# A change to a kernel

A Trainium2 kernel in raw Bass. Each change is traced through the code before it is run; then its result is given, and at the end why.

## The inputs

The reference program's inputs, by name, type and shape:

~~~text
x: float32 [6250, 256]
src: int32 [200000]
dst: int32 [200000]
L0_gnn_W: float32 [256, 256]
L0_gnn_att: float32 [1, 4, 128]
L0_gnn_b: float32 [256]
L0_mix_Wq: float32 [256, 8, 256]
L0_mix_bq: float32 [8, 256]
L0_mix_Wk: float32 [256, 8, 256]
L0_mix_bk: float32 [8, 256]
L0_mix_Wv: float32 [256, 8, 256]
L0_mix_bv: float32 [8, 256]
L0_mix_Wo: float32 [8, 256, 256]
L0_mix_bo: float32 [256]
L0_mix_proj: float32 [256, 256]
L0_mix_W1: float32 [256, 256]
L0_mix_bias1: float32 [256]
L0_mix_W2: float32 [256, 256]
L0_mix_bias2: float32 [256]
L0_mix_g1: float32 [256]
L0_mix_beta1: float32 [256]
L0_mix_g2: float32 [256]
L0_mix_beta2: float32 [256]
L0_ffn_gate_w: float32 [256, 8]
L0_ffn_gate_b: float32 [8]
L0_ffn_w1: float32 [8, 256, 1024]
L0_ffn_b1: float32 [8, 1024]
L0_ffn_w2: float32 [8, 1024, 256]
L0_ffn_b2: float32 [8, 256]
~~~

## The kernel

This version passes the check below. Parts that the changes do not touch are left out, as marked.

~~~python
import math
from contextlib import ExitStack, contextmanager
import concourse.bass as bass
from concourse import mybir
F32, I32 = mybir.dt.float32, mybir.dt.int32
F16, BF16 = mybir.dt.float16, mybir.dt.bfloat16
ALU, ACT, AX = mybir.AluOpType, mybir.ActivationFunctionType, mybir.AxisListType
ds = bass.ds
N, D, E = 6250, 256, 200000
P = 125
NT = N // P
GH, GD = 4, 64
H, M = 8, 256
NE, F = 8, 1024
# ... lines 15 to 19 left out
ROWW = D + GH
SR = 400
# ... lines 22 to 28 stand in the diff
def steps(engine, n, step):
    with engine.Fori(0, n // step) as i:
        yield i * step
def gps_layer(nc, x, src, dst, gW, gatt, gb, Wq, bq, Wk, bk, Wv, bv, Wo, bo, proj, W1, bias1, W2, bias2,
              g1, beta1, g2, beta2, gate_w, gate_b, w1, b1, w2, b2, out):
    ctx = ExitStack()
    with ctx:
        def sb(name, shape, dt=F32):
            return ctx.enter_context(nc.sbuf_tensor(name, shape, dt))
        def sem(name):
            return ctx.enter_context(nc.semaphore(name))
        def scratch(name, shape, dt=F32):
# ... lines 41 to 55 stand in the diff
        spare = sb("spare", [P, 2])
# ... lines 57 to 71 stand in the diff
        a_off = [0]
        def cut(shape, dt=F32, parts=128, at=None):
            n = math.prod(shape) * (2 if dt in (F16, BF16) else 4)
            o = a_off[0] if at is None else at
            a_off[0] = o + -(-n // 4)
            assert a_off[0] <= 9720, a_off[0]
            v = arena[0:parts, o:o + -(-n // 4)]
            if dt != F32:
                v = v.bitcast(dt)
            if len(shape) == 2:
                v = v.rearrange("p (a b) -> p a b", b=shape[1])
            if len(shape) == 3:
                v = v.rearrange("p (a b c) -> p a b c", b=shape[1], c=shape[2])
            if len(shape) == 4:
                v = v.rearrange("p (a b c d) -> p a b c d", b=shape[1], c=shape[2], d=shape[3])
            return v
        a_off[0] = 0
# ... lines 89 to 96 left out
        tat_at = a_off[0]
        tat = cut([CH * 2, D], F32, P)
        mx = cut([2 * GH], F32, P)
        mxa = cut([2 * GH], F32, P)
        firsts = cut([NS], F32, P + 1)
        first1 = arena[0:1, tat_at:tat_at + NS].bitcast(I32)
        first1f = arena[0:1, tat_at + NS:tat_at + 2 * NS]
        dq = cut([NT], F32, P + 1)
        cnt1 = cut([NT], F32, P + 1)
# ... lines 106 to 119 stand in the diff
        bmat = cut([2, D])
        wbase = a_off[0]
# ... lines 122 to 134 left out
        a_off[0] = wbase
# ... lines 136 to 143 left out
        bdram = scratch("mix_wv_wo", [H, 128, 2 * D])
        a_off[0] = 0
        tst = cut([NT, 6], F32, P)
        tln = [cut([NT], F32, P) for _ in range(8)]
        slot_out = cut([NT], I32, P)
# ... lines 149 to 172 stand in the diff
        xfs = [xc[k][:, 0, :] for k in (0, 1)]
# ... lines 174 to 180 stand in the diff
        xs = [cut([D], F32, P) for _ in range(CH)]
        oslot = [cut([1], I32, P) for _ in range(CH)]
        assert a_off[0] < fbase
        a_off[0] = tail
# ... lines 185 to 195 left out
        a_off[0] = tail
        yg = [cut([CH, D], F32, P) for _ in (0, 1)]
        msk = [cut([CH, D], I32, P) for _ in (0, 1)]
        fill = [cut([D], F32, P) for _ in range(3)]
# ... lines 200 to 203 left out
        def s(name):
            if name in kept:
                return kept[name]
# ... lines 207 to 213 stand in the diff
                nc.gpsimd.sem_clear(handle)
# ... lines 215 to 217 left out
        def hold(e, name, value, who="pool"):
            e.wait_ge(s(name), value)
            e.sem_inc(s(who + "_passed"), 1)
        xv = x.rearrange("(t p) d -> p t d", p=P)
        def less(t, n):
            return max(t - n, 0) if isinstance(t, int) else t + -n
        def pipeline(e, stages, n=NT, un=2):
            lag = max(a for a, _ in stages)
            ramp = lag + un - 1
            rounds = (n - ramp) // un
            for t in range(ramp):
                for a, step in stages:
                    if t >= a:
                        step((t - a) % un, (t - a) // un, t - a)
            with e.Fori(0, rounds) as i:
                for u in range(un):
                    for a, step in stages:
                        o = ramp + u - a
                        step(o % un, i + o // un, i * un + o)
            for t in range(ramp + un * rounds, n + lag):
                for a, step in stages:
                    if t - a < n:
                        step((t - a) % un, (t - a) // un, t - a)
        with nc.Block() as block:
# ... lines 242 to 247 stand in the diff
                av = gatt.rearrange("o h (s d) -> o s h d", s=2)
# ... lines 249 to 259 stand in the diff
                    sp.wait_ge(s("g_ready"), t + CH)
                    sp.dma_start(tv[:, ds(t, CH), 0:D], acc[:, ds(t, CH), :]).then_inc(s("table_in"), 16)
                sp.wait_ge(s("gacc_zero"), 1)
                for c in range(NE * CB * D // (P * 8 * D)):
                    sp.dma_start(ebuf[0:NE * CB, :].rearrange("(c p r) d -> c p (r d)", p=P, r=8)[c], gacc[:, :, :, :].rearrange("p a b c -> p (a b c)")[:, 0:8 * D]).then_inc(s("ebuf_zero"), 16)
# ... lines 265 to 267 left out
            def _(pool):
# ... lines 269 to 272 left out
                pool.memset(ident[:, :], 0.0).then_inc(s("id0"), 1)
                pool.wait_ge(s("id0"), 1)
                pool.affine_select(out=ident[:, :], in_=ident[:, :], compare_op=ALU.not_equal, fill=1.0, base=0,
                                   pattern=[[-1, 128]], channel_multiplier=1).then_inc(s("ident_ready"), 1)
# ... lines 277 to 290 stand in the diff
                        pool.wait_ge(s("rows_counted"), t)
                        pool.tensor_copy(rslot[k], ri[:, ds(t + k, 1)]).then_inc(s("rslot_ready"), 1)
                        hold(pool, "rslot_ready", t + (k + 1))
                        pool.indirect_dma_start(out=drow[:, k, :], out_offset=None, in_=dst.rearrange("(a b) -> a b", b=SR),
# ... lines 295 to 303 stand in the diff
                v.tensor_copy(first1f, first1).then_inc(s("first1f_ready"), 1)
# ... lines 305 to 342 left out
                v.scalar_tensor_tensor(gwf, bank[6][:, None, 0:D].broadcast_to([128, 2, D]), -1.0 / D, gwf, ALU.mult, ALU.add).then_inc(s("gwc"), 1)
                v.wait_ge(s("gwc"), 1)
# ... lines 345 to 351 stand in the diff
                    v.wait_ge(s("xn"), t + CH)
                    xn = acc[:, ds(t, CH), :]
                    hi, lo = (xa[k][:, ds(t, CH), 0:D] for k in (0, 1))
# ... lines 355 to 363 stand in the diff
                            v.wait_ge(s("cnt2"), t + (k - 1))
                        else:
                            v.wait_ge(s("cnt2"), t)
                        v.tensor_scalar(junk[:, k % 2, 0:SR], drow[:, k, :], dq[:, ds(t + k, 1)], 0.0, ALU.is_lt, ALU.add,
# ... lines 368 to 373 stand in the diff
                    v.scalar_tensor_tensor(lk, ht, 0.2, ht, ALU.mult, ALU.max).then_inc(s("leaky"), CH)
                    v.wait_ge(s("leaky"), t + CH)
                    t4 = tat.rearrange("p (c s) d -> p c s d", s=2)
# ... lines 377 to 394 stand in the diff
                v.wait_ge(s("mxd"), 5)
# ... lines 396 to 426 stand in the diff
# ... lines 427 to 429 left out
                with steps(a, NT, 2) as t:
                    for k in (0, 1):
                        a.wait_ge(s("xt_ps"), t + (k + 1))
                        a.activation(xt[:, ds(t + k, 1), :, 0:P].rearrange("p t j n -> p (t j) n"),
# ... lines 434 to 441 stand in the diff
                pe.wait_ge(s("ones_ready"), 2)
                pe.matmul(bank[7][0:P + 1, 0:NS], ones[0:1, 0:P + 1], first1f, start=True, stop=True).then_inc(s("firsts_bcast"), 1)
# ... lines 444 to 472 left out
                pe.transpose(bank[7][0:NT, 0:P + 1], offf, ident[0:P + 1, 0:P + 1]).then_inc(s("off_t"), 1)
# ... lines 474 to 567 stand in the diff
            def _(v):
                with v.Fori(0, H) as h:
                    for m in range(3):
                        v.wait_ge(s("wsum_ps"), h * 3 + (m + 1))
                        v.scalar_tensor_tensor(wraw[:, m], bank[m][:, None, 0:D].broadcast_to([128, 2, D]), -1.0 / D, wraw[:, m], ALU.mult, ALU.add).then_inc(s("wcen"), 1)
# ... lines 573 to 679 left out
                def out1(k, i, g):
# ... lines 681 to 684 left out
                    at = acc[:, ds(t, 2), :]
# ... lines 686 to 692 left out
                def add_ffn(k, i, g):
                    v.wait_ge(s("ffn_ps"), g + 1)
                    at = acc[:, ds(g * 2, 2), :]
# ... lines 696 to 707 left out
                with v.Fori(0, NT // CH // 2) as i:
                    for k in (0, 1):
                        t, c = i * 2 * CH + k * CH, i * 2 + k
                        for j in range(CH):
                            at = acc[:, ds(t + j, 1), :]
                            v.tensor_scalar(at, at, mean[:, ds(t + j, 1)], rstd[:, ds(t + j, 1)], ALU.subtract, ALU.mult).then_inc(s("mix_norm"), 1)
                        at = acc[:, ds(t, CH), :]
                        v.wait_ge(s("mix_norm"), t + CH)
                        v.tensor_tensor(at, at, g2b[:, None, :].broadcast_to([P, CH, D]), ALU.mult).then_inc(s("mix_g"), 1)
                        v.wait_ge(s(f"xc2_in{k}"), i * 16 + 16)
                        v.tensor_tensor(xc[k], xc[k], beta2b[:, None, :].broadcast_to([P, CH, D]), ALU.add).then_inc(s("mix_g"), 1)
                        v.wait_ge(s("mix_g"), c * 2 + 2)
# ... lines 720 to 749 stand in the diff
                    v.wait_ge(s("xf_turned"), less(t, 1))
                    v.tensor_scalar(xfs[k], acc[:, ds(t, 1), :].rearrange("p t d -> p (t d)"), mean[:, ds(t, 1)], rstd[:, ds(t, 1)], ALU.subtract, ALU.mult).then_inc(s("xf_ready"), 1)
                def logits(k, i, t):
                    v.wait_ge(s("lg_ps"), t + 1)
                    v.tensor_tensor(lg[:, ds(t, 1), :].rearrange("p t e -> p (t e)"), bank[2 + k][0:P, 0:NE], gateb, ALU.add).then_inc(s("logits"), 1)
# ... lines 755 to 898 left out
            def _(pe):
# ... lines 900 to 1018 left out
                def gate_logits(k, i, t):
                    pe.wait_ge(s("xft_ready"), t + 1)
                    pe.wait_ge(s("logits"), t)
                    for dh in (0, 1):
                        mm = pe.matmul(bank[2 + k][0:P, 0:NE], xft[k][:, dh, :], gate[:, dh, :], start=(dh == 0), stop=(dh == 1))
# ... lines 1024 to 1032 stand in the diff
            def _(sp):
                for k in range(CH):
                    sp.wait_ge(s(f"scattered{k}"), 16 * (NT // CH))
# ... lines 1036 to 1181 left out
~~~

## The check

Each version is built for the chip and then run in the instruction-level simulator with its race detector on. The run must end, and the outputs must be finite and agree with the reference within bounds. A version can fail by a data race, a semaphore race, a deadlock, NaN or inf, wrong values, a read of memory that it has not written, or a refusal by the build. The simulator fills memory that was never written with NaN and refuses most reads of bytes that still belong to an earlier tile.

## Change 1, to the kernel above

~~~diff
--- before.py
+++ after.py
@@ -22,7 +22,9 @@
 NS = E // SR
 WIN, BLK = 64, 4
 WB = WIN // BLK
-SHIFT = 36.0
+SHIFT = 32.0
+NBK = 64
+NSB = -(-NBK * NT // 512)
 CH = 5
 LCH = 10
 @contextmanager
@@ -41,15 +43,15 @@
             return nc.dram_tensor(name, shape, dt, kind="Internal").ap()
         table = scratch("gather_table", [N + 1, ROWW])
         srcpad = scratch("src_padded", [E + WIN], I32)
-        sums = scratch("neighbour_sums", [NT, P, BLK * ROWW])
+        by_degree = scratch("nodes_by_degree", [N, 2], I32)
+        sums = scratch("neighbour_sums", [N, ROWW])
         acc = sb("acc", [P, NT, D])
         xa_full = [sb(f"xa{i}", [128, NT, D + 2], F16) for i in (0, 1)]
         xa = [full[0:P] for full in xa_full]
-        xt = sb("xt", [128, NT, 4, 128], F16)
+        xt = xt_all = sb("xt", [128, NT, 4, 128], F16)
         mean = sb("mean", [P, NT])
         rstd = sb("rstd", [P, NT])
         wf = sb("wf", [P, NT, 2 * GH])
-        wsum = sb("wsum", [P, NT, BLK, GH])
         ident = sb("ident", [128, 128])
         identh = sb("identh", [128, 128], F16)
         ones = sb("ones", [128, 128])
@@ -57,15 +59,14 @@
         nones = sb("nones", [1, 128])
         bank = [ctx.enter_context(nc.psum_tensor(f"bank{i}", [128, 512], F32)) for i in range(8)]
         gacc = sb("gacc", [P, 2, BLK, ROWW])
-        offi = sb("offi", [P + 1, NT], I32)
-        deg = sb("deg", [P, NT])
-        nblk = sb("nblk", [1, 5, NT], I32)
-        woff = sb("woff", [P, 1], I32)
-        wrem = sb("wrem", [P, 1])
-        widx = sb("widx", [P, WIN], I32)
-        wmask = sb("wmask", [P, WIN])
-        wval = sb("wval", [P, WIN])
-        gidx = sb("gidx", [P, WIN], I32)
+        rank = sb("rank", [P, NT], I32)
+        perm = sb("perm", [P, NT, 2], I32)
+        nblk = sb("nblk", [1, 4, NT], I32)
+        woff = [sb(f"woff{k}", [P, 1], I32) for k in (0, 1)]
+        wrem = [sb(f"wrem{k}", [P, 1]) for k in (0, 1)]
+        widx = [sb(f"widx{k}", [P, WIN], I32) for k in (0, 1)]
+        wmask = sb("wmask", [P, WIN], I32)
+        gidx = [sb(f"gidx{k}", [P, WIN], I32) for k in (0, 1)]
         kpos = sb("kpos", [P, WIN])
         zrow = sb("zrow", [1, ROWW])
         arena = sb("arena", [128, 9720])
@@ -106,14 +107,31 @@
         cnt2 = cut([NT], F32, P + 1)
         offf = cut([NT], F32, P + 1)
         ri = cut([NT], I32, P + 1)
+        junk_at = a_off[0]
         junk = cut([2, 512], F16, P + 1)
         rslot = [cut([1], I32, P + 1) for _ in range(CH)]
+        drow_at = a_off[0]
         drow = cut([CH, SR], I32, P + 1)
+        srcs = arena[0:P, drow_at:drow_at + E // P].bitcast(I32)
         offT = cut([P + 1], F32, NT)
         degT = cut([P], F32, NT)
         mxd = cut([4], F32, NT)
-        nrow = arena[0:1, tat_at:tat_at + 4 * NT].rearrange("p (a b) -> p a b", b=NT)
-        nsum = arena[0:1, tat_at + 4 * NT:tat_at + 6 * NT].rearrange("p (a b) -> p a b", b=NT)
+        lk_at = tat_at - CH * D
+        tot = arena[0:P, lk_at:lk_at + NBK * NT].rearrange("p (b t) -> p b t", t=NT)
+        tri = arena[0:P, junk_at:junk_at + P]
+        trih = arena[0:P, junk_at + 126:junk_at + 190].bitcast(BF16)[:, 0:P]
+        onesh = arena[0:P, junk_at + 190:junk_at + 254].bitcast(BF16)[:, 0:P]
+        bids_i = arena[0:P, junk_at + 254:junk_at + 254 + NBK].bitcast(I32)
+        bids = arena[0:P, junk_at + 320:junk_at + 320 + NBK]
+        oh = arena[0:P, drow_at:drow_at + NBK * NT // 2].bitcast(BF16).rearrange("p (b t) -> p b t", t=NT)
+        o = drow_at + NBK * NT // 2
+        nrow = arena[0:1, o:o + 4 * NT].rearrange("p (a b) -> p a b", b=NT)
+        nsum = arena[0:1, o + 4 * NT:o + 6 * NT].rearrange("p (a b) -> p a b", b=NT)
+        entry = arena[0:P, o + 6 * NT:o + 8 * NT].bitcast(I32).rearrange("p (t a) -> p t a", a=2)
+        bucket = cnt1[0:P]
+        degs = arena[0:P, tat_at + 2000:tat_at + 2000 + NT]
+        pslot = [arena[0:P, tat_at + 2050 + 15 * c:tat_at + 2055 + 15 * c].bitcast(I32) for c in (0, 1)]
+        eslot = [arena[0:P, tat_at + 2055 + 15 * c:tat_at + 2065 + 15 * c].bitcast(I32).rearrange("p (t a) -> p t a", a=2) for c in (0, 1)]
         mxi = cut([2], I32, NT)
         a_off[0] = 0
         wc = [cut([2, 2, 2 * D], F16) for _ in (0, 1)]
@@ -149,24 +167,28 @@
         slot_in = cut([NT], I32, P)
         pk = cut([NT], F32, P)
         b1t = cut([NE, F // 128])
+        gate = cut([2, NE])
+        gateb = cut([NE], F32, P)
         tail = a_off[0]
         g1b, beta1b, g2b, beta2b, bias2b, gnnb = (cut([D], F32, P) for _ in range(6))
         W1s, W2s = (cut([2, D]) for _ in (0, 1))
         b1r = cut([128], F32, 2)
         bias1t = cut([2])
-        gate = cut([2, NE])
-        gateb = cut([NE], F32, P)
         xc = [cut([CH, D], F32, P) for _ in (0, 1)]
         fbase = a_off[0]
         ot = [cut([2, 2 * P]) for _ in (0, 1)]
         ht = [cut([2, 2 * P]) for _ in (0, 1)]
         a_off[0] = fbase
-        nsum_in = [cut([BLK * ROWW], F32, P) for _ in (0, 1)]
-        gn = [cut([D], F32, P) for _ in (0, 1)]
-        fz = cut([NT, GH], F32, P)
+        a_off[0] = tail
+        gs = [cut([CH, ROWW], F32, P) for _ in (0, 1)]
+        own = [cut([CH, ROWW], F32, P) for _ in (0, 1)]
+        gslot = [cut([CH], I32, P) for _ in (0, 1)]
+        zw = cut([NT, GH], F32, P)
         zpart = cut([GH], F32, P)
         zall = cut([GH], F32, P)
-        wfs = arena[0:P, fbase:fbase + NT * BLK * GH].rearrange("p (t b h) -> p t b h", b=BLK, h=GH)
+        assert a_off[0] < fbase + 500
+        a_off[0] = fbase + 500
+        scaled = xt_all[:, :, :, :].rearrange("p t j n -> p (t j n)").bitcast(F32)[0:P].rearrange("p (t d) -> p t d", d=D)
         lg = cut([NT, NE], F32, P)
         xft = [arena[:, fbase + k * 250:fbase + k * 250 + 250].rearrange("p (a b) -> p a b", a=2) for k in (0, 1)]
         o1 = [xc[k][:, 0:2, :] for k in (0, 1)]
@@ -174,7 +196,7 @@
         a_off[0] = tail
         rmax, rsum, rinv, ridx, rpos, rkept, rdump, rslot_o, rtmp = (cut([NT], F32, P) for _ in range(9))
         rex, roh, rtot, rscan, rall = (cut([NT, NE], F32, P) for _ in range(5))
-        tri = cut([P], F32, P)
+        upper = cut([P], F32, P)
         down = cut([NE], F32, P)
         downi = cut([NE], I32, P)
         node = cut([NT], I32, P)
@@ -207,7 +229,7 @@
             if name not in S:
                 S[name] = nc.alloc_semaphore(name)
             return S[name]
-        for name in [f"row_in{k}" for k in range(CH)] + ["widx_in"] + [f"added{j}" for j in range(BLK)] + [f"scattered{k}" for k in range(CH)] + ["yg_in0", "yg_in1"]:
+        for name in [f"row_in{k}" for k in range(CH)] + ["widx_in", "more_in", "entries_out0", "entries_out1", "gs_in0", "gs_in1"] + [f"added{j}" for j in range(BLK)] + [f"scattered{k}" for k in range(CH)] + ["yg_in0", "yg_in1"]:
             kept[name] = sem(name)
         def next_part():
             for handle in S.values():
@@ -242,6 +264,7 @@
             @block.sync
             def _(sp):
                 sp.dma_start(first1, dst.rearrange("(a b) -> a b", b=SR)[:, 0:1].rearrange("a b -> b a"), allow_slow_non_contiguous=True).then_inc(s("firsts_in"), 16)
+                sp.dma_start(srcs, src.rearrange("(p b) -> p b", p=P)).then_inc(s("src_in"), 16)
                 for c in range(NT // LCH):
                     sp.dma_start(acc[:, c * LCH:(c + 1) * LCH, :], xv[:, c * LCH:(c + 1) * LCH, :]).then_inc(s(f"x_in{c}"), 16)
                 sp.dma_start(gwf, gW.rearrange("(a p) n -> p a n", p=128)).then_inc(s("gw_in"), 16)
@@ -249,11 +272,12 @@
                 for k in (0, 1):
                     sp.dma_start(attb[:, k, :].rearrange("p (h d) -> p h d", d=GD),
                                  av[:, k].broadcast_to([P, GH, GD])).then_inc(s("att_in"), 16)
-                sp.dma_start(srcpad[0:E].rearrange("(a b) -> a b", a=16), src.rearrange("(a b) -> a b", a=16)).then_inc(s("src_in"), 16)
+                sp.wait_ge(s("src_plus"), 1)
+                sp.dma_start(srcpad[0:E].rearrange("(p b) -> p b", p=P), srcs).then_inc(s("src_out"), 16)
                 sp.wait_ge(s("zeros_ready"), 1)
-                sp.dma_start(srcpad[E:E + WIN].rearrange("(o n) -> o n", o=1), zrow[0:1, 0:WIN].bitcast(I32)).then_inc(s("src_in"), 16)
-                sp.dma_start(table[N:N + 1, :], zrow[:, :]).then_inc(s("table_in"), 16)
-                tv = table[0:N, :].rearrange("(t p) d -> p t d", p=P)
+                sp.dma_start(srcpad[E:E + WIN].rearrange("(o n) -> o n", o=1), zrow[0:1, 0:WIN].bitcast(I32)).then_inc(s("src_out"), 16)
+                sp.dma_start(table[0:1, :], zrow[:, :]).then_inc(s("table_in"), 16)
+                tv = table[1:N + 1, :].rearrange("(t p) d -> p t d", p=P)
                 sp.wait_ge(s("w_ready"), 1)
                 sp.dma_start(tv[:, :, D:D + GH], wf[:, :, 0:GH]).then_inc(s("table_in"), 16)
                 with steps(sp, NT, CH) as t:
@@ -277,14 +301,17 @@
                 pool.wait_ge(s("ident_ready"), 1)
                 pool.tensor_copy(identh[:, :], ident[:, :]).then_inc(s("identh_ready"), 1)
                 pool.iota(ri, pattern=[[P, NT]], base=0, channel_multiplier=1).then_inc(s("iotas"), 1)
-                pool.iota(gidx[:, :], pattern=[[1, WIN]], base=0, channel_multiplier=0).then_inc(s("iotas"), 1)
+                pool.iota(gidx[0][:, :], pattern=[[1, WIN]], base=0, channel_multiplier=0).then_inc(s("iotas"), 1)
                 pool.memset(eps, LN_EPS).then_inc(s("eps_ready"), 1)
                 pool.memset(shf, SHIFT).then_inc(s("eps_ready"), 1)
                 pool.wait_ge(s("iotas"), 2)
                 pool.tensor_copy(dq, ri).then_inc(s("dq_ready"), 1)
-                pool.tensor_copy(kpos[:, :], gidx[:, :]).then_inc(s("kpos_ready"), 1)
+                pool.tensor_copy(kpos[:, :], gidx[0][:, :]).then_inc(s("kpos_ready"), 1)
                 for k in (0, 1):
                     pool.memset(xa[k][:, :, D:D + 2], 1.0 - k).then_inc(s("xa_ones"), 1)
+                pool.wait_ge(s("src_in"), 16)
+                pool.tensor_scalar(srcs, srcs, 1.0, None, ALU.add).then_inc(s("src_plus"), 1)
+                pool.wait_ge(s("src_out"), 32)
                 pool.wait_ge(s("ri_ready"), 1)
                 with steps(pool, NT, CH) as t:
                     for k in range(CH):
@@ -295,9 +322,27 @@
                                                 in_offset=bass.IndirectOffsetOnAxis(ap=rslot[k], axis=0)).then_inc(s(f"row_in{k}"), 16)
                 pool.wait_ge(s("mx_ready"), 1)
                 pool.partition_all_reduce(mxa, mx, P, bass.bass_isa.ReduceOp.max).then_inc(s("mxa_ready"), 1)
-                pool.wait_ge(s("nblk_ready"), 1)
-                pool.wait_ge(s("deg_ready"), 1)
-                pool.wait_ge(s("src_in"), 32)
+                pool.wait_ge(s("rows_counted"), NT)
+                pool.memset(tri, -1.0).then_inc(s("sort_consts"), 1)
+                pool.tensor_copy(onesh, ones[0:P, 0:P]).then_inc(s("sort_consts"), 1)
+                pool.iota(bids_i, pattern=[[1, NBK]], base=0, channel_multiplier=0).then_inc(s("sort_consts"), 1)
+                pool.wait_ge(s("sort_consts"), 3)
+                pool.affine_select(out=tri, in_=tri, compare_op=ALU.is_ge, fill=0.0, base=-1, pattern=[[-1, P]], channel_multiplier=1).then_inc(s("sort_consts"), 1)
+                pool.tensor_copy(bids, bids_i).then_inc(s("sort_consts"), 1)
+                pool.wait_ge(s("sort_consts"), 5)
+                pool.tensor_copy(trih, tri).then_inc(s("sort_consts"), 1)
+                pool.wait_ge(s("rank_ready"), 1)
+                pool.wait_ge(s("entry_ready"), 2)
+                with pool.Fori(0, NT // CH // 2) as i:
+                    for c in (0, 1):
+                        t = i * 2 * CH + c * CH
+                        hold(pool, f"entries_out{c}", i * 16 * CH)
+                        pool.tensor_copy(pslot[c], rank[:, ds(t, CH)]).then_inc(s("entry_slot"), 1)
+                        pool.tensor_copy(eslot[c].bitcast(F32), entry[:, ds(t, CH), :].bitcast(F32)).then_inc(s("entry_slot"), 1)
+                        hold(pool, "entry_slot", i * 4 + (c * 2 + 2))
+                        for j in range(CH):
+                            pool.indirect_dma_start(out=by_degree, out_offset=bass.IndirectOffsetOnAxis(ap=pslot[c][:, j:j + 1], axis=0),
+                                                    in_=eslot[c][:, j, :], in_offset=None).then_inc(s(f"entries_out{c}"), 16)
             @block.vector
             def _(v):
                 v.wait_ge(s("firsts_in"), 16)
@@ -345,7 +390,8 @@
                 v.tensor_copy(gw[:, 0], gwf).then_inc(s("gwh"), 1)
                 v.wait_ge(s("gwh"), 1)
                 v.tensor_tensor(gw[:, 1], gwf, gw[:, 0], ALU.subtract).then_inc(s("gw_ready"), 1)
-                with steps(v, NT, CH) as t:
+                with v.Fori(0, NT // CH) as i:
+                    t = i * CH
                     for k in range(CH):
                         xn = acc[:, ds(t + k, 1), :]
                         v.tensor_scalar(xn, xn, mean[:, ds(t + k, 1)], rstd[:, ds(t + k, 1)], ALU.subtract, ALU.mult).then_inc(s("xn"), 1)
@@ -355,9 +401,6 @@
                     v.tensor_scalar(hi, xn, 1.0, None, ALU.add).then_inc(s("xa_hi"), CH)
                     v.wait_ge(s("xa_hi"), t + CH)
                     v.scalar_tensor_tensor(lo, xn, 1.0, hi, ALU.add, ALU.subtract).then_inc(s("xa_ready"), CH)
-                v.wait_ge(s("att_in"), 32)
-                with v.Fori(0, NT // CH) as i:
-                    t = i * CH
                     for k in range(CH):
                         v.wait_ge(s(f"row_in{k}"), i * 16 + 16)
                         if k >= 2:
@@ -368,6 +411,9 @@
                                         accum_out=cnt2[:, ds(t + k, 1)]).then_inc(s("cnt2"), 1)
                     v.wait_ge(s("cnt2"), t + CH)
                     v.sem_inc(s("rows_counted"), CH)
+                v.wait_ge(s("att_in"), 32)
+                with v.Fori(0, NT // CH) as i:
+                    t = i * CH
                     v.wait_ge(s("h_ready"), t + CH)
                     v.wait_ge(s("scored"), t)
                     ht = acc[:, ds(t, CH), :]
@@ -377,18 +423,47 @@
                     v.tensor_tensor(t4, lk[:, :, None, :].broadcast_to([P, CH, 2, D]), attb[:, None, :, :].broadcast_to([P, CH, 2, D]), ALU.mult).then_inc(s("tat_ready"), CH)
                     v.wait_ge(s("tat_ready"), t + CH)
                     v.tensor_reduce(wf[:, ds(t, CH), :].rearrange("p t h -> p (t h)"), tat.rearrange("p c (h d) -> p (c h) d", d=GD), AX.X, ALU.add).then_inc(s("scored"), CH)
+                v.wait_ge(s("scored"), NT)
+                v.tensor_reduce(mx, wf[:, :, :].rearrange("p t h -> p h t"), AX.X, ALU.max).then_inc(s("mx_ready"), 1)
                 v.scalar_tensor_tensor(offf, ri, float(SR), cnt2, ALU.mult, ALU.add).then_inc(s("off_ready"), 1)
                 v.wait_ge(s("off_ready"), 1)
-                v.tensor_copy(offi[:, :], offf).then_inc(s("offi_ready"), 1)
+                v.wait_ge(s("mx_ready"), 1)
+                v.tensor_copy(entry[:, :, 0], offf[0:P]).then_inc(s("entry_ready"), 1)
                 v.wait_ge(s("off_t"), 1)
                 v.tensor_copy(offT, bank[7][0:NT, 0:P + 1]).then_inc(s("offT"), 1)
                 v.wait_ge(s("offT"), 1)
                 v.tensor_tensor(degT, offT[:, 1:P + 1], offT[:, 0:P], ALU.subtract).then_inc(s("degT"), 1)
-                v.wait_ge(s("degT"), 1)
-                v.tensor_reduce(mxd[:, 0:1], degT, AX.X, ALU.max).then_inc(s("mxd"), 1)
+                v.wait_ge(s("deg_t"), 1)
+                v.tensor_copy(entry[:, :, 1].bitcast(F32), bank[6][0:P, 0:NT]).then_inc(s("entry_ready"), 1)
+                v.tensor_scalar(bucket, bank[6][0:P, 0:NT], float(NBK - 1), None, ALU.min).then_inc(s("bucket_ready"), 1)
+                v.wait_ge(s("sort_consts"), 6)
+                v.wait_ge(s("bucket_ready"), 1)
+                v.tensor_tensor(oh, bids[:, :, None].broadcast_to([P, NBK, NT]), bucket[:, None, :].broadcast_to([P, NBK, NT]), ALU.is_equal).then_inc(s("oh_ready"), 1)
+                v.wait_ge(s("tot_ready"), NSB)
+                flat = tot.rearrange("p b t -> p (b t)")
+                v.tensor_tensor_scan(flat, flat, flat, 0.0, ALU.add, ALU.bypass).then_inc(s("sorting"), 1)
+                v.wait_ge(s("sorting"), 1)
+                v.wait_ge(s("below_ps"), NSB)
+                for c in range(NSB):
+                    n = min(512, NBK * NT - 512 * c)
+                    v.tensor_tensor(flat[:, 512 * c:512 * c + n], flat[:, 512 * c:512 * c + n], bank[c][0:P, 0:n], ALU.add).then_inc(s("sorting"), 1)
+                v.wait_ge(s("sorting"), 1 + NSB)
+                v.tensor_tensor(tot, tot, oh, ALU.mult).then_inc(s("sorting"), 1)
+                v.wait_ge(s("sorting"), 2 + NSB)
+                v.tensor_reduce(bucket, tot.rearrange("p b t -> p t b"), AX.X, ALU.add).then_inc(s("sorting"), 1)
+                v.wait_ge(s("sorting"), 3 + NSB)
+                v.tensor_scalar(rank[:, :], bucket, -1.0, None, ALU.add).then_inc(s("rank_ready"), 1)
+                v.wait_ge(s("mxa_ready"), 1)
+                v.tensor_tensor(wf[:, :, :], wf[:, :, :], mxa[:, None, :].broadcast_to([P, NT, 2 * GH]), ALU.subtract).then_inc(s("score_shifted"), 1)
+                v.wait_ge(s("w_ready"), 1)
+                with steps(v, NT, CH) as t:
+                    g4 = acc[:, ds(t, CH), :].rearrange("p t (h d) -> p t h d", d=GD)
+                    v.tensor_tensor(g4, g4, wf[:, ds(t, CH), 0:GH].rearrange("p t (h o) -> p t h o", o=1).broadcast_to([P, CH, GH, GD]), ALU.mult).then_inc(s("g_ready"), CH)
+                v.wait_ge(s("sorted_t"), 1)
+                v.tensor_reduce(mxd[:, 0:1], bank[5][0:NT, 0:P], AX.X, ALU.max).then_inc(s("mxd"), 1)
                 v.wait_ge(s("mxd"), 1)
                 v.tensor_scalar(mxi[:, 0:1], mxd[:, 0:1], 1.0, float(BLK - 1), ALU.max, ALU.add).then_inc(s("mxd"), 1)
-                v.tensor_scalar(mxi[:, 1:2], mxd[:, 0:1], 1.0, float(WIN - 1), ALU.max, ALU.add).then_inc(s("mxd"), 1)
+                v.tensor_scalar(mxi[:, 1:2], mxd[:, 0:1], 1.0, -1.0, ALU.max, ALU.add).then_inc(s("mxd"), 1)
                 v.wait_ge(s("mxd"), 3)
                 v.tensor_scalar(mxi[:, 0:1], mxi[:, 0:1], 2, None, ALU.arith_shift_right).then_inc(s("mxd"), 1)
                 v.tensor_scalar(mxi[:, 1:2], mxi[:, 1:2], 6, None, ALU.arith_shift_right).then_inc(s("mxd"), 1)
@@ -396,31 +471,18 @@
                 v.tensor_scalar(mxd[:, 0:1], mxi[:, 0:1], float(WB), None, ALU.min).then_inc(s("mxd"), 1)
                 v.tensor_copy(mxd[:, 1:2], mxi[:, 1:2]).then_inc(s("mxd"), 1)
                 v.wait_ge(s("mxd"), 7)
-                v.tensor_scalar(mxd[:, 3:4], mxd[:, 1:2], -1.0, float(WB), ALU.add, ALU.mult).then_inc(s("mxd"), 1)
+                v.tensor_scalar(mxd[:, 3:4], mxd[:, 1:2], float(WB), None, ALU.mult).then_inc(s("mxd"), 1)
                 v.wait_ge(s("mxd"), 8)
                 v.tensor_tensor(mxd[:, 2:3], mxd[:, 3:4], mxd[:, 0:1], ALU.add).then_inc(s("mxd"), 1)
-                v.wait_ge(s("deg_t"), 1)
-                v.tensor_copy(deg[:, :], bank[6][0:P, 0:NT]).then_inc(s("deg_ready"), 1)
                 v.wait_ge(s("nblk_t"), 1)
-                v.tensor_copy(nrow, bank[5][0:1, 0:4 * NT].rearrange("p (a b) -> p a b", b=NT)).then_inc(s("nrow"), 1)
+                v.tensor_copy(nrow, bank[4][0:1, 0:4 * NT].rearrange("p (a b) -> p a b", b=NT)).then_inc(s("nrow"), 1)
                 v.wait_ge(s("nrow"), 1)
                 for k, what in ((0, 2), (1, 1)):
                     v.tensor_tensor_scan(nsum[:, k, :], nrow[:, what, :], nrow[:, what, :], 0.0, ALU.add, ALU.bypass).then_inc(s("nrow"), 1)
                 v.wait_ge(s("nrow"), 3)
                 for k, what in ((0, 2), (1, 1)):
                     v.tensor_tensor(nblk[:, 2 + k, :], nsum[:, k, :], nrow[:, what, :], ALU.subtract).then_inc(s("nrow"), 1)
-                v.tensor_copy(nblk[:, 4, :], nsum[:, 0, :]).then_inc(s("nrow"), 1)
                 v.tensor_copy(nblk[:, 0:2, :], nrow[:, 0:2, :]).then_inc(s("nrow"), 1)
-                v.wait_ge(s("nrow"), 7)
-                v.engine_nop().then_inc(s("nblk_ready"), 1)
-                v.wait_ge(s("scored"), NT)
-                v.tensor_reduce(mx, wf[:, :, :].rearrange("p t h -> p h t"), AX.X, ALU.max).then_inc(s("mx_ready"), 1)
-                v.wait_ge(s("mxa_ready"), 1)
-                v.tensor_tensor(wf[:, :, :], wf[:, :, :], mxa[:, None, :].broadcast_to([P, NT, 2 * GH]), ALU.subtract).then_inc(s("score_shifted"), 1)
-                v.wait_ge(s("w_ready"), 1)
-                with steps(v, NT, CH) as t:
-                    g4 = acc[:, ds(t, CH), :].rearrange("p t (h d) -> p t h d", d=GD)
-                    v.tensor_tensor(g4, g4, wf[:, ds(t, CH), 0:GH].rearrange("p t (h o) -> p t h o", o=1).broadcast_to([P, CH, GH, GD]), ALU.mult).then_inc(s("g_ready"), CH)
             @block.scalar
             def _(a):
                 a.wait_ge(s("var_ready"), 1)
@@ -434,8 +496,17 @@
                                      bank[k][:, 0:256].bitcast(F16).rearrange("p (j n) -> p j n", j=4)[:, :, 0:P], ACT.Copy).then_inc(s("xt_ready"), 1)
                         a.wait_ge(s("h_ps"), t + (k + 1))
                         a.activation(acc[:, ds(t + k, 1), :].rearrange("p t d -> p (t d)"), bank[2 + k][0:P, 0:D], ACT.Copy).then_inc(s("h_ready"), 1)
+                for c in range(NSB):
+                    n = min(512, NBK * NT - 512 * c)
+                    a.wait_ge(s("tot_ps"), c + 1)
+                    a.activation(tot.rearrange("p b t -> p (b t)")[:, 512 * c:512 * c + n], bank[c][0:P, 0:n], ACT.Copy).then_inc(s("tot_ready"), 1)
                 a.wait_ge(s("score_shifted"), 1)
                 a.activation(wf[:, :, :], wf[:, :, :], ACT.Exp, bias=shf).then_inc(s("w_ready"), 1)
+                for c in (0, 1):
+                    a.wait_ge(s(f"entries_out{c}"), 16 * NT // 2)
+                a.dma_start(perm[:, :, :], by_degree.rearrange("(t p) a -> p t a", p=P)).then_inc(s("perm_in"), 16)
+                a.wait_ge(s("perm_in"), 16)
+                a.activation(degs, perm[:, :, 1].bitcast(F32), ACT.Copy).then_inc(s("degs_ready"), 1)
             @block.tensor
             def _(pe):
                 pe.wait_ge(s("first1f_ready"), 1)
@@ -474,94 +545,132 @@
                 pe.wait_ge(s("degT"), 1)
                 pe.wait_ge(s("gwc"), 1)
                 pe.transpose(bank[6][0:P, 0:NT], degT, ident[0:NT, 0:NT]).then_inc(s("deg_t"), 1)
+                pe.wait_ge(s("oh_ready"), 1)
+                pe.wait_ge(s("h_ready"), NT)
+                ohf = oh.rearrange("p b t -> p (b t)")
+                for w, done in ((onesh, "tot_ps"), (trih, "below_ps")):
+                    for c in range(NSB):
+                        if done == "below_ps":
+                            pe.wait_ge(s("tot_ready"), c + 1)
+                        n = min(512, NBK * NT - 512 * c)
+                        pe.matmul(bank[c][0:P, 0:n], w, ohf[:, 512 * c:512 * c + n], start=True, stop=True).then_inc(s(done), 1)
+                pe.wait_ge(s("degs_ready"), 1)
+                pe.wait_ge(s("rank_ready"), 1)
+                pe.transpose(bank[5][0:NT, 0:P], degs, ident[0:P, 0:P]).then_inc(s("sorted_t"), 1)
                 pe.wait_ge(s("mxd"), 9)
                 for k in range(4):
-                    mm = pe.transpose(bank[5][0:1, k * NT:(k + 1) * NT], mxd[:, k:k + 1], ident[0:NT, 0:NT])
+                    mm = pe.transpose(bank[4][0:1, k * NT:(k + 1) * NT], mxd[:, k:k + 1], ident[0:NT, 0:NT])
                 mm.then_inc(s("nblk_t"), 1)
         next_part()
         with nc.Block() as block:
             @block.sync
             def _(sp):
-                def start_sums(t, k):
-                    sp.dma_start(gacc[:, k, 0, :], table[0:N, :].rearrange("(t p) d -> t p d", p=P)[ds(t, 1)].rearrange("t p d -> p (t d)")).then_inc(s(f"sum_start{k}"), 16)
-                    sp.dma_start(gacc[:, k, 1:BLK, :].rearrange("p a b -> p (a b)"),
-                                 table[N:N + 1, 0:ROWW].rearrange("o (a b) -> o a b", a=1).broadcast_to([P, BLK - 1, ROWW])).then_inc(s(f"sum_start{k}"), 16)
-                for k in (0, 1):
-                    start_sums(k, k)
+                def start_sums(k):
+                    sp.dma_start(gacc[:, k].rearrange("p a b -> p (a b)"), table[0:1, :].rearrange("o (a b) -> o a b", a=1).broadcast_to([P, BLK, ROWW])).then_inc(s(f"sum_start{k}"), 16)
                 def store_sums(t, k, n):
                     sp.wait_ge(s("sum_ready"), t + 1)
-                    sp.dma_start(sums[ds(t, 1)].rearrange("t p d -> p (t d)"), gacc[:, k].rearrange("p a b -> p (a b)")).then_inc(s(f"sum_stored{k}"), 16)
+                    sp.dma_start(sums[ds(t * P, P), :], gacc[:, k, 0, :]).then_inc(s(f"sum_stored{k}"), 16)
                     sp.wait_ge(s(f"sum_stored{k}"), n * 16 + 16)
+                for k in (0, 1):
+                    start_sums(k)
                 with sp.Fori(0, NT // 2 - 1) as i:
                     for k in (0, 1):
                         store_sums(i * 2 + k, k, i)
-                        start_sums(i * 2 + (k + 2), k)
+                        start_sums(k)
                 for k in (0, 1):
                     store_sums(NT - 2 + k, k, NT // 2 - 1)
                 for k in (0, 1):
-                    sp.wait_ge(s(f"sum_stored{k}"), 16 * (NT // 2))
-                sp.wait_ge(s("fz_ready"), 1)
-                def load_sums(k, i, t):
-                    sp.wait_ge(s("gn_red"), less(t, 1))
-                    sp.dma_start(nsum_in[k], sums[ds(t, 1)].rearrange("t p d -> p (t d)")).then_inc(s(f"sums_in{k}"), 16)
-                pipeline(sp, [(0, load_sums)])
+                    sp.wait_ge(s(f"xc2_used{k}"), NT // CH // 2)
+                tv = table[1:N + 1, :].rearrange("(t p) d -> p t d", p=P)
+                with sp.Fori(0, NT // CH // 2) as i:
+                    for k in (0, 1):
+                        sp.wait_ge(s(f"gs_used{k}"), i)
+                        sp.dma_start(own[k], tv[:, ds(i * 2 * CH + k * CH, CH), :]).then_inc(s(f"own_in{k}"), 16)
             @block.gpsimd
             def _(pool):
-                def window(n):
-                    pool.indirect_dma_start(out=widx[:, :], out_offset=None, in_=srcpad.rearrange("(n o) -> n o", o=1),
-                                            in_offset=bass.IndirectOffsetOnAxis(ap=woff[:, 0:1], axis=0)).then_inc(s("widx_in"), 16)
-                    pool.tensor_scalar(wmask[:, :], kpos[:, :], wrem[:, 0:1], None, ALU.is_lt).then_inc(s("wmask"), 1)
-                    hold(pool, "widx_in", n * 16 + 16)
-                    pool.tensor_scalar(wval[:, :], widx[:, :], float(-N), None, ALU.add).then_inc(s("wmask"), 1)
-                    hold(pool, "wmask", n * 4 + 2)
-                    pool.tensor_tensor(wval[:, :], wval[:, :], wmask[:, :], ALU.mult).then_inc(s("wmask"), 1)
-                    hold(pool, "wmask", n * 4 + 3)
-                    pool.tensor_scalar(gidx[:, :], wval[:, :], float(N), None, ALU.add).then_inc(s("wmask"), 1)
-                    hold(pool, "wmask", n * 4 + 4)
+                def index_ops(k, name, n):
+                    pool.tensor_scalar(wmask[:, :], kpos[:, :], wrem[k][:, 0:1], None, ALU.is_lt).then_inc(s(name), 1)
+                    hold(pool, name, n + 1)
+                    pool.tensor_tensor(gidx[k][:, :], widx[k][:, :], wmask[:, :], ALU.mult).then_inc(s(name), 1)
+                    hold(pool, name, n + 2)
+                def fetch_window(k, name):
+                    pool.indirect_dma_start(out=widx[k][:, :], out_offset=None, in_=srcpad.rearrange("(n o) -> n o", o=1),
+                                            in_offset=bass.IndirectOffsetOnAxis(ap=woff[k][:, 0:1], axis=0)).then_inc(s(name), 16)
+                def fetch_first(t, k):
+                    pool.tensor_copy(woff[k][:, :], perm[:, ds(t, 1), 0:1].rearrange("p t a -> p (t a)")).then_inc(s("wcopies"), 1)
+                    pool.tensor_copy(wrem[k][:, :], perm[:, ds(t, 1), 1:2].rearrange("p t a -> p (t a)").bitcast(F32)).then_inc(s("wcopies"), 1)
+                    hold(pool, "wcopies", t * 2 + 2)
+                    fetch_window(k, "widx_in")
                 def gathers(k, b, n):
                     for j in range(BLK):
                         hold(pool, f"added{j}", n * 16)
                         pool.indirect_dma_start(out=gacc[:, k, j, :], out_offset=None, in_=table,
-                                                in_offset=bass.IndirectOffsetOnAxis(ap=gidx[:, BLK * b + j:BLK * b + j + 1], axis=0),
+                                                in_offset=bass.IndirectOffsetOnAxis(ap=gidx[k][:, BLK * b + j:BLK * b + j + 1], axis=0),
                                                 compute_op=ALU.add).then_inc(s(f"added{j}"), 16)
-                with pool.Fori(0, NT // 2) as i:
-                    for k in (0, 1):
-                        t = i * 2 + k
-                        nb = pool.value_load(nblk[0:1, 0, ds(t, 1)], min_val=1, max_val=WB)
-                        nw = pool.value_load(nblk[0:1, 1, ds(t, 1)], min_val=1, max_val=E // WIN + 1)
-                        bsum = pool.value_load(nblk[0:1, 2, ds(t, 1)], min_val=0, max_val=E)
-                        wsumr = pool.value_load(nblk[0:1, 3, ds(t, 1)], min_val=0, max_val=E)
-                        bend = pool.value_load(nblk[0:1, 4, ds(t, 1)], min_val=0, max_val=E)
-                        pool.tensor_copy(woff[:, :], offi[0:P, ds(t, 1)]).then_inc(s("wcopies"), 1)
-                        pool.tensor_copy(wrem[:, :], deg[:, ds(t, 1)]).then_inc(s("wcopies"), 1)
-                        hold(pool, "wcopies", wsumr * 2 + 2)
-                        window(wsumr)
-                        hold(pool, f"sum_start{k}", i * 32 + 32)
-                        gathers(k, 0, bsum)
-                        for b in range(1, WB):
-                            with pool.If(nb > b):
-                                gathers(k, b, bsum + b)
-                        with pool.If(nw > 1):
-                            with pool.Fori(1, nw) as w:
-                                for j in range(BLK):
-                                    hold(pool, f"added{j}", (bsum + w * WB) * 16)
-                                pool.tensor_scalar(woff[:, :], woff[:, :], float(WIN), float(E), ALU.add, ALU.min).then_inc(s("wcopies"), 1)
-                                pool.tensor_scalar(wrem[:, :], wrem[:, :], float(-WIN), None, ALU.add).then_inc(s("wcopies"), 1)
-                                hold(pool, "wcopies", (wsumr + w) * 2 + 2)
-                                window(wsumr + w)
-                                for b in range(WB):
-                                    gathers(k, b, bsum + w * WB + b)
+                def finish(k, t):
+                    pool.tensor_tensor(gacc[:, k, 0:2, :], gacc[:, k, 0:2, :], gacc[:, k, 2:4, :], ALU.add).then_inc(s("halved"), 1)
+                    hold(pool, "halved", t + 1)
+                    pool.tensor_tensor(gacc[:, k, 0, :], gacc[:, k, 0, :], gacc[:, k, 1, :], ALU.add).then_inc(s("sum_ready"), 1)
+                def tile(t, k, n, first=False, last=False):
+                    nb = pool.value_load(nblk[0:1, 0, ds(t, 1)], min_val=1, max_val=WB)
+                    more = pool.value_load(nblk[0:1, 1, ds(t, 1)], min_val=0, max_val=E // WIN)
+                    before = pool.value_load(nblk[0:1, 2, ds(t, 1)], min_val=0, max_val=E)
+                    mbefore = pool.value_load(nblk[0:1, 3, ds(t, 1)], min_val=0, max_val=E)
+                    hold(pool, f"sum_start{k}", n * 16 + 16)
+                    gathers(k, 0, before)
+                    if not first:
+                        finish(1 - k, t - 1 if isinstance(t, int) else t + -1)
+                    if not last:
+                        fetch_first(t + 1, 1 - k)
+                    for b in range(1, WB):
+                        with pool.If(nb > b):
+                            gathers(k, b, before + b)
+                    with pool.If(more > 0):
+                        with pool.Fori(0, more) as w:
+                            for j in range(BLK):
+                                hold(pool, f"added{j}", (before + w * WB + WB) * 16)
+                            pool.tensor_scalar(woff[k][:, :], woff[k][:, :], float(WIN), float(E), ALU.add, ALU.min).then_inc(s("more_ops"), 1)
+                            pool.tensor_scalar(wrem[k][:, :], wrem[k][:, :], float(-WIN), None, ALU.add).then_inc(s("more_ops"), 1)
+                            hold(pool, "more_ops", (mbefore + w) * 4 + 2)
+                            fetch_window(k, "more_in")
+                            hold(pool, "more_in", (mbefore + w) * 16 + 16)
+                            index_ops(k, "more_ops", (mbefore + w) * 4 + 2)
+                            for b in range(WB):
+                                gathers(k, b, before + (w * WB + (WB + b)))
+                    if not last:
+                        hold(pool, "widx_in", t * 16 + 32)
+                        index_ops(1 - k, "index_ops", t * 2 + 2)
+                    else:
                         for j in range(BLK):
-                            hold(pool, f"added{j}", bend * 16)
-                        pool.tensor_copy(wsum[:, ds(t, 1), :, :].rearrange("p t a b -> p (t a) b"), gacc[:, k, :, D:ROWW]).then_inc(s("sum_ready"), 1)
+                            hold(pool, f"added{j}", (before + nb + more * WB) * 16)
+                        finish(k, t)
+                fetch_first(0, 0)
+                hold(pool, "widx_in", 16)
+                index_ops(0, "index_ops", 0)
+                tile(0, 0, 0, first=True)
+                with pool.Fori(0, NT // 2 - 1) as i:
+                    tile(i * 2 + 1, 1, i)
+                    tile(i * 2 + 2, 0, i + 1)
+                tile(NT - 1, 1, NT // 2 - 1, last=True)
+                for k in (0, 1):
+                    pool.wait_ge(s(f"sum_stored{k}"), 16 * (NT // 2))
+                    pool.wait_ge(s(f"xc2_used{k}"), NT // CH // 2)
+                with pool.Fori(0, NT // CH // 2) as i:
+                    for c in (0, 1):
+                        hold(pool, f"gs_used{c}", i)
+                        pool.tensor_copy(gslot[c], rank[:, ds(i * 2 * CH + c * CH, CH)]).then_inc(s("gslot"), 1)
+                        hold(pool, "gslot", i * 2 + (c + 1))
+                        for j in range(CH):
+                            pool.indirect_dma_start(out=gs[c][:, j, :], out_offset=None, in_=sums,
+                                                    in_offset=bass.IndirectOffsetOnAxis(ap=gslot[c][:, j:j + 1], axis=0)).then_inc(s(f"gs_in{c}"), 16)
                 pool.wait_ge(s("zpart"), 1)
                 pool.partition_all_reduce(zall, zpart, P, bass.bass_isa.ReduceOp.add).then_inc(s("zall"), 1)
                 pool.wait_ge(s("logits"), NT)
-                pool.memset(tri, 1.0).then_inc(s("rt"), 1)
+                pool.memset(upper, 1.0).then_inc(s("rt"), 1)
                 pool.iota(downi, pattern=[[-1, NE]], base=NE, channel_multiplier=0).then_inc(s("rt"), 1)
                 pool.iota(node, pattern=[[P, NT]], base=NE * CB, channel_multiplier=1).then_inc(s("rt"), 1)
                 pool.wait_ge(s("rt"), 3)
-                pool.affine_select(out=tri, in_=tri, compare_op=ALU.is_ge, fill=0.0, base=0, pattern=[[1, P]], channel_multiplier=-1).then_inc(s("rt"), 1)
+                pool.affine_select(out=upper, in_=upper, compare_op=ALU.is_ge, fill=0.0, base=0, pattern=[[1, P]], channel_multiplier=-1).then_inc(s("rt"), 1)
                 pool.tensor_copy(down, downi).then_inc(s("rt"), 1)
                 pool.tensor_copy(rdump, node).then_inc(s("rt"), 1)
             @block.vector
@@ -720,30 +829,29 @@
                         v.tensor_tensor(at, at, xc[k], ALU.add).then_inc(s(f"xc2_used{k}"), 1)
                 for k in (0, 1):
                     v.wait_ge(s(f"xc2_used{k}"), NT // CH // 2)
-                v.wait_ge(s("sum_ready"), NT)
-                v.tensor_tensor(wfs, wsum[:, :, :, :], wf[:, :, None, GH:2 * GH].broadcast_to([P, NT, BLK, GH]), ALU.mult).then_inc(s("z"), 1)
-                v.wait_ge(s("z"), 1)
-                v.tensor_reduce(zpart, wfs.rearrange("p t b h -> p h (t b)"), AX.X, ALU.add).then_inc(s("zpart"), 1)
+                f4 = wf[:, :, GH:2 * GH]
+                with v.Fori(0, NT // CH // 2) as i:
+                    for k in (0, 1):
+                        t, n = i * 2 * CH + k * CH, i * 4 + k * 2
+                        v.wait_ge(s(f"own_in{k}"), i * 16 + 16)
+                        v.wait_ge(s(f"gs_in{k}"), i * 16 * CH + 16 * CH)
+                        v.tensor_tensor(gs[k], gs[k], own[k], ALU.add).then_inc(s("own_added"), 1)
+                        v.wait_ge(s("own_added"), i * 2 + (k + 1))
+                        v.tensor_tensor(zw[:, ds(t, CH), :], gs[k][:, :, D:ROWW], f4[:, ds(t, CH), :], ALU.mult).then_inc(s("scaled"), 1)
+                        v.tensor_tensor(scaled[:, ds(t, CH), :].rearrange("p t (h d) -> p t h d", d=GD), gs[k][:, :, 0:D].rearrange("p t (h d) -> p t h d", d=GD),
+                                        f4[:, ds(t, CH), :, None].broadcast_to([P, CH, GH, GD]), ALU.mult).then_inc(s("scaled"), 1)
+                        v.wait_ge(s("scaled"), n + 2)
+                        v.sem_inc(s(f"gs_used{k}"), 1)
+                v.tensor_reduce(zpart, zw.rearrange("p t h -> p h t"), AX.X, ALU.add).then_inc(s("zpart"), 1)
+                v.wait_ge(s("zpart"), 1)
                 v.wait_ge(s("zall"), 1)
                 v.reciprocal(zpart, zall).then_inc(s("z"), 1)
-                v.wait_ge(s("z"), 2)
-                v.tensor_tensor(fz, wf[:, :, GH:2 * GH], zpart[:, None, :].broadcast_to([P, NT, GH]), ALU.mult).then_inc(s("fz_ready"), 1)
-                v.wait_ge(s("fz_ready"), 1)
-                def reduce_sums(k, i, t):
-                    v.wait_ge(s(f"sums_in{k}"), i * 16 + 16)
-                    v.tensor_reduce(gn[k], nsum_in[k].rearrange("p (b c) -> p c b", b=BLK)[:, 0:D, :], AX.X, ALU.add).then_inc(s("gn_red"), 1)
-                def scale_sums(k, i, t):
-                    v.wait_ge(s("gn_red"), t + 1)
-                    g = gn[k].rearrange("p (h d) -> p h d", h=GH)
-                    v.tensor_tensor(g, g, fz[:, ds(t, 1), :].rearrange("p t (h o) -> p (t h) o", o=1).broadcast_to([P, GH, GD]), ALU.mult).then_inc(s("gn_scaled"), 1)
-                def add_sums(k, i, t):
-                    v.wait_ge(s("gn_scaled"), t + 1)
-                    at = acc[:, ds(t, 1), :].rearrange("p t d -> p (t d)")
-                    v.tensor_tensor(at, at, gn[k], ALU.add).then_inc(s("gn_added"), 1)
-                def stats3(k, i, t):
-                    v.wait_ge(s("gn_added"), t + 1)
+                v.wait_ge(s("z"), 1)
+                for h in range(GH):
+                    v.scalar_tensor_tensor(acc[:, :, GD * h:GD * h + GD], scaled[:, :, GD * h:GD * h + GD], zpart[:, h:h + 1], acc[:, :, GD * h:GD * h + GD], ALU.mult, ALU.add).then_inc(s("acc_sum"), 1)
+                v.wait_ge(s("acc_sum"), GH)
+                with v.Fori(0, NT) as t:
                     stats_of(t, "acc_new")
-                pipeline(v, [(2, stats3), (1, add_sums), (0, reduce_sums), (0, scale_sums)])
                 v.wait_ge(s("acc_new"), NT)
                 norm_stats(2, LN_EPS)
                 def gate_norm(k, i, t):
@@ -1024,9 +1132,9 @@
                     mm.then_inc(s("lg_ps"), 1)
                 pipeline(pe, [(0, turn_xf), (1, gate_logits)])
                 pe.wait_ge(s("onehot_ready"), 1)
-                oh = roh.rearrange("p t e -> p (t e)")
-                pe.matmul(bank[0][0:P, 0:NT * NE], tri, oh, start=True, stop=True)
-                pe.matmul(bank[1][0:P, 0:NT * NE], ones[0:P, 0:P], oh, start=True, stop=True).then_inc(s("counts_ps"), 1)
+                one_hot = roh.rearrange("p t e -> p (t e)")
+                pe.matmul(bank[0][0:P, 0:NT * NE], upper, one_hot, start=True, stop=True)
+                pe.matmul(bank[1][0:P, 0:NT * NE], ones[0:P, 0:P], one_hot, start=True, stop=True).then_inc(s("counts_ps"), 1)
         next_part()
         with nc.Block() as block:
             @block.sync
~~~

### Trace

1. The hunks in order.
- Constants: SHIFT 32, NBK=64, NSB=ceil(3200/512)=7.
- Buffers: `by_degree` and a row-shaped `sums` in DRAM; `rank`, `perm`, paired `woff/wrem/widx/gidx`; `wsum`, `deg`, `offi`, `wval` go.
- Arena aliases: `srcs`, `tot`, `tri/trih/onesh/bids`, `oh`, `nrow/nsum/entry`, `degs`, `pslot/eslot`.
- Tail layout: `gate/gateb` move ahead of `tail`; `gs/own/gslot/zw`; `scaled` over `xt`; `upper` replaces `tri`.
- Kept semaphores: `more_in`, `entries_out*`, `gs_in*`.
- Part 1: sync (src+1, zero row 0), pool (sort constants, scatter), vector (counting moved, sort), scalar (tot, perm), tensor (banks 0 to 6, 5, 4).
- Part 2: sync, pool tile pipeline, vector finish; tensor renames.

2. Arena aliases. `junk` is 2*512*2/4 = 512 words; `bids` ends at 320+64=384, and 126+64=190, 190+64=254, 254+64=318 do not overlap. `drow` is 5*400=2000 words; `oh` takes 1600, `nrow` 200, `nsum` 100, `entry` 100: exactly 2000. `srcs` takes 1600. `tat` is 2560; `tot` covers lk_at to tat_at+1920, `degs` from 2000, the last `eslot` ends at 2080. That `lk` is the 1280 words before `tat` is in left-out lines.

3. Does `srcs` collide with row gathers into `drow`? Pool adds 1 after `src_in` 16; sync stores after `src_plus`; pool then runs `pool.wait_ge(s("src_out"), 32)`, the sum of both stores. Row DMAs come later. Closed.

4. Does moving the counting into the first vector loop make a cycle? At i=0 vector waits `row_in0` 16. Pool needs `src_out` 32, which needs `src_plus` (pool) and `zeros_ready` (left out), then `ri_ready`. Vector text between the left-out block and the loop shows no `ri_ready`, so it comes before the loop. Pool's trip at t=5 waits `rows_counted` 5, given after the first trip. Nothing there waits for `h_ready`. No cycle.

5. Sort arithmetic. `affine_select` keeps -1 where p-1-j>=0, so `trih[k,m]` = -1 for k>m. The scan of `tot` counts nodes through bucket b, tile t; the second matmul subtracts those with k>m; then -1. That gives a unique rank from 0 to 6249. Counts are exact in fp32 and 0/1/-1 in bf16. Degrees above 63 share a bucket, but the per-tile maximum is taken afterwards from real `degs`, so it stays correct.

6. Banks. Bank 6 holds the transposed degrees; two vector reads precede `oh`, and tensor waits `oh_ready`. Banks 2 and 3 are guarded by `pe.wait_ge(s("h_ready"), NT)`. The second pass over bank c waits `tot_ready` c+1, so scalar has read it. Bank 5 is reused after `rank_ready`, bank 4 after `mxd` 9; vector's reads of both ended before `rank_ready`. `trih` and `onesh` reach tensor through `sort_consts` 6, then `oh_ready`. No bank conflict.

7. Part 1 order. Pool: `mx_ready`, all-reduce, six constants, `rank_ready`, scatter. Vector gives `mx_ready` before it asks for `sort_consts` 6 and gives `rank_ready` before waiting `mxa_ready`. Scalar copies seven banks, then waits `score_shifted`, which comes after the rank. Vector reaches `sorted_t` after `w_ready`. No two of these wait on each other.

8. Scatter counts. Each buffer has 5 DMAs per trip: 80. `hold(pool, f"entries_out{c}", i * 16 * CH)` gives 0, 80, ..., 320; the final wait is 16*50/2 = 400 = 5*80. `entry_slot` reaches 4i+2 and 4i+4. Could the offset change in the copy? It is copied as F32 bits, a subnormal below 200000; a same-dtype copy makes no integer conversion. The Trainium skill does not say that a copy flushes subnormals.

9. `mxd`: 1, then 3, 5, 7, 8, 9. The second column is (max(deg,1)-1)>>6, the windows beyond the first; the total is 16*more+nb. Whenever more>0, nb is 16. Both exclusive prefix sums agree with the use in `tile`. The last `nblk` writes increment `nrow` to 6 with no later wait; part 2 reads them after the block ends and `next_part()`, whose ending lines are left out. This is a residual risk.

10. Pool tiles. Tile 0: `sum_start0` 16, gathers at 0, `fetch_first(1,1)` with `wcopies` 4, `widx_in` hold 32, `index_ops` 3 and 4. Tile 1 (n=0): `sum_start1` 16; its four `added{j}` holds at `before` prove that tile 0's gathers ended, then `finish(0,0)` waits `halved` 1 and gives `sum_ready` 1. Tile 2 (n=1) waits `sum_start0` 32: the first fill plus the one after `sum_stored0`. Tile 49 (n=24) waits 400 = 25*16; stores also total 400.

11. Is `gidx[1-k]` rewritten while DMAs read it? Its readers are tile t-1's gathers, all held at `before`. In the extra-window loop the hold is (before+16w+16)*16, covering every gather on `gidx[k]`. `more_ops` runs 4m+2, 4m+3, 4m+4, and `more_in` 16(m+1). `woff[1-k]` had its fetch held before reuse. Does sync refill too early? It waits `sum_stored`, itself after the second addition. A masked index becomes 0, the zero row; the others are src+1, at most 6250 in a 6251-row table.

12. Tail reuse. `gs`, `own` and `gslot` end at tail+5210; `xc` ends at fbase = tail+5250; `zw`, `zpart`, `zall` reach tail+5418, below fbase+500. Pool and sync both wait `xc2_used` 5 for both k before writing there, after vector's last `xc` use. `gate/gateb` lie below `tail`, so they survive. `xft` overlays `zw`, but `xf_ready` follows `acc_sum` 4. Routing buffers: 450+2000+125+16+50+1280+5=3926 < 5250, so the assert holds.

13. `scaled` needs 50*256*4 = 51200 bytes; `xt` has 50*4*128*2 = 51200. Vector writes it after the last `xc2_used`; the attention reads of `xt` are in left-out lines, and no printed line later reads `xt` as features. `gs_used` reaches i+1 after `scaled` n+2, `gs_in` waits 80(i+1), `own_in` 16(i+1): all agree with the issuers.

14. Values. The self row, formerly the start of `gacc`, is added from `own`, also into the normaliser through columns D to ROWW. Unnormalised terms reach about e^64 = 6e27 times counts, below fp32's limit, and 1/z stays normal. `sums` is gathered by rank, undoing the sort.

15. No printed line yields a fault. The riskiest new access is the overwrite of `gidx` and `gacc` beside in-flight accumulating gathers; `hold(pool, f"added{j}", n * 16)` closes it. Left are the unseen uses of `xt`, the place of `lk` and the end of part 1. A pass is forecast.

Verdict before the run: it passes the check (chance of passing: 76 in 100).

### Result

The version passed the check.

## Why change 1 passed

A near version was refused by the build:

~~~text
AssertionError: tensor_tensor on nc.gpsimd: an integer mult needs in0, in1 and out of one dtype, got dt.int32, dt.float32 and dt.int32 (neuron-cc: NCC_EBIR028 "Integer TensorTensor operation mult requires matching dtypes for all operands"); convert first, or use nc.vector.tensor_tensor
  line 1287, in kernel: gps_layer(nc, *args)
  line 589, in gps_layer: @block.gpsimd
  line 649, in _: index_ops(0, "index_ops", 0)
  line 594, in index_ops: pool.tensor_tensor(gidx[k][:, :], widx[k][:, :], wmask[:, :], ALU.mult).then_inc(s(name), 1)
~~~

From that version to this one:

~~~diff
--- before.py
+++ after.py
@@ -66,5 +66,5 @@
         wrem = [sb(f"wrem{k}", [P, 1]) for k in (0, 1)]
         widx = [sb(f"widx{k}", [P, WIN], I32) for k in (0, 1)]
-        wmask = sb("wmask", [P, WIN])
+        wmask = sb("wmask", [P, WIN], I32)
         gidx = [sb(f"gidx{k}", [P, WIN], I32) for k in (0, 1)]
         kpos = sb("kpos", [P, WIN])
~~~

The easiest place to break was the new mask multiply on the Pool engine: `pool.tensor_tensor(gidx[k][:, :], widx[k][:, :], wmask[:, :], ALU.mult)`. Both `widx` and `gidx` are declared I32, so this is an integer multiply.

The near version differs in one line, `wmask = sb("wmask", [P, WIN])`, which takes the default F32. The build refused it at `index_ops(0, "index_ops", 0)`: an integer mult needs in0, in1 and out of one dtype, and it got int32, float32 and int32.

This version declares `wmask = sb("wmask", [P, WIN], I32)`, so all three operands agree. The rule comes from the message; the skill page's matching-dtype statement concerns the exact Pool add, not mult.

The kernel before the change kept `wmask` and `wval` both F32 and multiplied those two. The F32 mask became a hazard only once `wval` was dropped and the index was multiplied directly.

The `is_lt` into an I32 mask gives 0 or 1, and the product is at most 6250, well below 2^24, so the index survives whichever arithmetic is used. A masked slot becomes 0, the zero row that `table[0:1, :]` now holds. The run also bears out the ordering by `added{j}`, `widx_in` and `sum_ready`, in the simulator only.

On a chip. No chip run of this version is shown, and a pass in the simulator leaves that open.

The trace in hindsight. Steps 10 and 11 did most to carry the pass: holds of 32 on `widx_in`, `halved` 1, `sum_start` 400 = 25*16 and `more_ops` up to 4m+4 all recount. Step 12's 5210, 5250, 5418 and 3926 words recount too. Step 11 took "A masked index becomes 0" from the multiply without checking its operand dtypes, and step 1 did not list the `wmask` dtype, so the risk that the near version met was left open. Steps 2, 4, 9 and 13 leaned on left-out lines: the place of `lk`, `ri_ready`, the end of part 1, and `xt`. The run settles these for the simulator, together with step 8's doubt about subnormals in the copy.

To carry over. When a change removes a float intermediate so that a Pool `tensor_tensor` multiply works on integer indices directly, check that both inputs and the output are declared with one dtype, including a mask whose declaration relied on a float default.
